# Full DLRM tower kernel in raw Bass: embedding gather, folded symmetric CIN weights, moment matmuls and the top MLP, with hand-placed semaphores

A Trainium2 kernel in raw Bass, reviewed for correctness before it was run.

## The reference

~~~python
import numpy as np
import jax
import jax.numpy as jnp
def _softmax(x, axis=-1):
    return jax.nn.softmax(x, axis=axis)
def _gelu(x):
    return jax.nn.gelu(x, approximate=True)
def _silu(x):
    return jax.nn.silu(x)
def _sigmoid(x):
    return jax.nn.sigmoid(x)
def _layernorm(x, axis=-1, eps=1e-05):
    m = jnp.mean(x, axis=axis, keepdims=True)
    v = jnp.var(x, axis=axis, keepdims=True)
    return (x - m) / jnp.sqrt(v + eps)
def _scatter_add(tgt, idx, src, axis=0):
    return tgt.at[idx].add(src)
def _segment_sum(src, seg, n):
    return jax.ops.segment_sum(src, seg, n)
kernel_name = 'mk_dlrm_tower_d1_rec_r8_26dc84'
def setup_inputs(seed: int=0):
    np.random.seed(seed)
    _w = jnp.asarray
    def _rec_inputs():
        import jax
        import jax.numpy as jnp
        _tk = jax.random.key(seed)
        dense_ctx = jax.random.normal(jax.random.fold_in(_tk, 190), (512, 16), jnp.float32)
        ids = jnp.stack([jax.random.randint(jax.random.fold_in(_tk, 200 + f), (512,), 0, v, jnp.int32) for f, v in enumerate([125000, 1250, 12500, 125000, 125000, 12500, 12500, 125000, 12500, 125000, 12500, 125000, 125000, 1250, 1000, 1250, 12500, 12500, 1250, 1250, 1000, 1000, 1000, 1250, 1250, 1250])], axis=1)
        tbl_0 = 0.05 * jax.random.normal(jax.random.fold_in(_tk, 500 + 0), (125000, 32), jnp.float32)
        tbl_1 = 0.05 * jax.random.normal(jax.random.fold_in(_tk, 500 + 1), (1250, 32), jnp.float32)
        tbl_2 = 0.05 * jax.random.normal(jax.random.fold_in(_tk, 500 + 2), (12500, 32), jnp.float32)
        tbl_3 = 0.05 * jax.random.normal(jax.random.fold_in(_tk, 500 + 3), (125000, 32), jnp.float32)
        tbl_4 = 0.05 * jax.random.normal(jax.random.fold_in(_tk, 500 + 4), (125000, 32), jnp.float32)
        tbl_5 = 0.05 * jax.random.normal(jax.random.fold_in(_tk, 500 + 5), (12500, 32), jnp.float32)
        tbl_6 = 0.05 * jax.random.normal(jax.random.fold_in(_tk, 500 + 6), (12500, 32), jnp.float32)
        tbl_7 = 0.05 * jax.random.normal(jax.random.fold_in(_tk, 500 + 7), (125000, 32), jnp.float32)
        tbl_8 = 0.05 * jax.random.normal(jax.random.fold_in(_tk, 500 + 8), (12500, 32), jnp.float32)
        tbl_9 = 0.05 * jax.random.normal(jax.random.fold_in(_tk, 500 + 9), (125000, 32), jnp.float32)
        tbl_10 = 0.05 * jax.random.normal(jax.random.fold_in(_tk, 500 + 10), (12500, 32), jnp.float32)
        tbl_11 = 0.05 * jax.random.normal(jax.random.fold_in(_tk, 500 + 11), (125000, 32), jnp.float32)
        tbl_12 = 0.05 * jax.random.normal(jax.random.fold_in(_tk, 500 + 12), (125000, 32), jnp.float32)
        tbl_13 = 0.05 * jax.random.normal(jax.random.fold_in(_tk, 500 + 13), (1250, 32), jnp.float32)
        tbl_14 = 0.05 * jax.random.normal(jax.random.fold_in(_tk, 500 + 14), (1000, 32), jnp.float32)
        tbl_15 = 0.05 * jax.random.normal(jax.random.fold_in(_tk, 500 + 15), (1250, 32), jnp.float32)
        tbl_16 = 0.05 * jax.random.normal(jax.random.fold_in(_tk, 500 + 16), (12500, 32), jnp.float32)
        tbl_17 = 0.05 * jax.random.normal(jax.random.fold_in(_tk, 500 + 17), (12500, 32), jnp.float32)
        tbl_18 = 0.05 * jax.random.normal(jax.random.fold_in(_tk, 500 + 18), (1250, 32), jnp.float32)
        tbl_19 = 0.05 * jax.random.normal(jax.random.fold_in(_tk, 500 + 19), (1250, 32), jnp.float32)
        tbl_20 = 0.05 * jax.random.normal(jax.random.fold_in(_tk, 500 + 20), (1000, 32), jnp.float32)
        tbl_21 = 0.05 * jax.random.normal(jax.random.fold_in(_tk, 500 + 21), (1000, 32), jnp.float32)
        tbl_22 = 0.05 * jax.random.normal(jax.random.fold_in(_tk, 500 + 22), (1000, 32), jnp.float32)
        tbl_23 = 0.05 * jax.random.normal(jax.random.fold_in(_tk, 500 + 23), (1250, 32), jnp.float32)
        tbl_24 = 0.05 * jax.random.normal(jax.random.fold_in(_tk, 500 + 24), (1250, 32), jnp.float32)
        tbl_25 = 0.05 * jax.random.normal(jax.random.fold_in(_tk, 500 + 25), (1250, 32), jnp.float32)
        _rk = jax.random.fold_in(_tk, 7)
        W_top1 = 0.0606339 * jax.random.normal(jax.random.fold_in(_tk, 801), (272, 512), jnp.float32)
        W_top2 = 0.0441942 * jax.random.normal(jax.random.fold_in(_tk, 802), (512, 256), jnp.float32)
        W_top3 = 0.0625 * jax.random.normal(jax.random.fold_in(_tk, 803), (256, 1), jnp.float32)
        b_top1 = jnp.zeros((512,), jnp.float32)
        b_top2 = jnp.zeros((256,), jnp.float32)
        return (dense_ctx, ids, tbl_0, tbl_1, tbl_2, tbl_3, tbl_4, tbl_5, tbl_6, tbl_7, tbl_8, tbl_9, tbl_10, tbl_11, tbl_12, tbl_13, tbl_14, tbl_15, tbl_16, tbl_17, tbl_18, tbl_19, tbl_20, tbl_21, tbl_22, tbl_23, tbl_24, tbl_25, W_top1, b_top1, W_top2, b_top2, W_top3)
    dense_ctx, ids, tbl_0, tbl_1, tbl_2, tbl_3, tbl_4, tbl_5, tbl_6, tbl_7, tbl_8, tbl_9, tbl_10, tbl_11, tbl_12, tbl_13, tbl_14, tbl_15, tbl_16, tbl_17, tbl_18, tbl_19, tbl_20, tbl_21, tbl_22, tbl_23, tbl_24, tbl_25, W_top1, b_top1, W_top2, b_top2, W_top3 = _rec_inputs()
    def _L0_rec_setup():
        import jax, jax.numpy as jnp
        import numpy as np
        M_FIELDS = 26
        H1 = 128
        H2 = 128
        BATCH = 256
        EMB_K = 32
        def _cin_layer(x_prev, x0, W, b):
            return jnp.einsum('bik,bjk,hij->bhk', x_prev, x0, W) + b[None, :, None]
        key = jax.random.key(seed)
        k0, k1, k2, k3, k4 = jax.random.split(key, 5)
        inputs = jax.random.normal(k0, (BATCH, M_FIELDS, EMB_K), dtype=jnp.float32)
        W1 = jax.random.normal(k1, (H1, M_FIELDS, M_FIELDS), dtype=jnp.float32) * 0.05
        b1 = jax.random.normal(k2, (H1,), dtype=jnp.float32) * 0.05
        W2 = jax.random.normal(k3, (H2, H1, M_FIELDS), dtype=jnp.float32) * 0.05
        b2 = jax.random.normal(k4, (H2,), dtype=jnp.float32) * 0.05
        return {'inputs': inputs, 'W1': W1, 'b1': b1, 'W2': W2, 'b2': b2}
    _L0_rec_all = _L0_rec_setup()
    _L0_rec_in = {k: v for k, v in _L0_rec_all.items() if k in ('W1', 'b1', 'W2', 'b2')}
    del _L0_rec_all
    return {'dense_ctx': dense_ctx, 'ids': ids, 'tbl_0': tbl_0, 'tbl_1': tbl_1, 'tbl_2': tbl_2, 'tbl_3': tbl_3, 'tbl_4': tbl_4, 'tbl_5': tbl_5, 'tbl_6': tbl_6, 'tbl_7': tbl_7, 'tbl_8': tbl_8, 'tbl_9': tbl_9, 'tbl_10': tbl_10, 'tbl_11': tbl_11, 'tbl_12': tbl_12, 'tbl_13': tbl_13, 'tbl_14': tbl_14, 'tbl_15': tbl_15, 'tbl_16': tbl_16, 'tbl_17': tbl_17, 'tbl_18': tbl_18, 'tbl_19': tbl_19, 'tbl_20': tbl_20, 'tbl_21': tbl_21, 'tbl_22': tbl_22, 'tbl_23': tbl_23, 'tbl_24': tbl_24, 'tbl_25': tbl_25, 'W_top1': W_top1, 'b_top1': b_top1, 'W_top2': W_top2, 'b_top2': b_top2, 'W_top3': W_top3, 'L0_rec_W1': _L0_rec_in['W1'], 'L0_rec_b1': _L0_rec_in['b1'], 'L0_rec_W2': _L0_rec_in['W2'], 'L0_rec_b2': _L0_rec_in['b2']}
def reference(dense_ctx, ids, tbl_0, tbl_1, tbl_2, tbl_3, tbl_4, tbl_5, tbl_6, tbl_7, tbl_8, tbl_9, tbl_10, tbl_11, tbl_12, tbl_13, tbl_14, tbl_15, tbl_16, tbl_17, tbl_18, tbl_19, tbl_20, tbl_21, tbl_22, tbl_23, tbl_24, tbl_25, W_top1, b_top1, W_top2, b_top2, W_top3, L0_rec_W1, L0_rec_b1, L0_rec_W2, L0_rec_b2):
    import jax
    import jax.numpy as jnp
    def _L0_rec_ref(inputs, W1, b1, W2, b2):
        import jax, jax.numpy as jnp
        import numpy as np
        M_FIELDS = 26
        H1 = 128
        H2 = 128
        BATCH = 256
        EMB_K = 32
        def _cin_layer(x_prev, x0, W, b):
            return jnp.einsum('bik,bjk,hij->bhk', x_prev, x0, W) + b[None, :, None]
        x1 = _cin_layer(inputs, inputs, W1, b1)
        x2 = _cin_layer(x1, inputs, W2, b2)
        res = jnp.concatenate([x1, x2], axis=1)
        return jnp.sum(res, axis=-1)
    e = jnp.stack([tbl_0[ids[:, 0]], tbl_1[ids[:, 1]], tbl_2[ids[:, 2]], tbl_3[ids[:, 3]], tbl_4[ids[:, 4]], tbl_5[ids[:, 5]], tbl_6[ids[:, 6]], tbl_7[ids[:, 7]], tbl_8[ids[:, 8]], tbl_9[ids[:, 9]], tbl_10[ids[:, 10]], tbl_11[ids[:, 11]], tbl_12[ids[:, 12]], tbl_13[ids[:, 13]], tbl_14[ids[:, 14]], tbl_15[ids[:, 15]], tbl_16[ids[:, 16]], tbl_17[ids[:, 17]], tbl_18[ids[:, 18]], tbl_19[ids[:, 19]], tbl_20[ids[:, 20]], tbl_21[ids[:, 21]], tbl_22[ids[:, 22]], tbl_23[ids[:, 23]], tbl_24[ids[:, 24]], tbl_25[ids[:, 25]]], axis=1)
    z = _L0_rec_ref(e, L0_rec_W1, L0_rec_b1, L0_rec_W2, L0_rec_b2)
    z = z.reshape(z.shape[0], -1)
    h = jnp.concatenate([z, dense_ctx], axis=1)
    h = jnp.maximum(h @ W_top1 + b_top1, 0.0)
    h = jnp.maximum(h @ W_top2 + b_top2, 0.0)
    y = h @ W_top3
    return y
_drawn_inputs = setup_inputs
def setup_inputs(seed=0):
    import zlib
    import numpy as np
    out = dict(_drawn_inputs(seed))
    spreads = {'b_top1': (0.0, 2.0), 'b_top2': (0.0, 0.8)}
    factors = {'tbl_0': 8.0,
     'tbl_1': 8.0,
     'tbl_2': 8.0,
     'tbl_3': 8.0,
     'tbl_4': 8.0,
     'tbl_5': 8.0,
     'tbl_6': 8.0,
     'tbl_7': 8.0,
     'tbl_8': 8.0,
     'tbl_9': 8.0,
     'tbl_10': 8.0,
     'tbl_11': 8.0,
     'tbl_12': 8.0,
     'tbl_13': 8.0,
     'tbl_14': 8.0,
     'tbl_15': 8.0,
     'tbl_16': 8.0,
     'tbl_17': 8.0,
     'tbl_18': 8.0,
     'tbl_19': 8.0,
     'tbl_20': 8.0,
     'tbl_21': 7.594,
     'tbl_22': 8.0,
     'tbl_23': 8.0,
     'tbl_24': 8.0,
     'tbl_25': 8.0,
     'L0_rec_W1': 8.0,
     'L0_rec_W2': 4.303,
     'dense_ctx': 6.586}
    for name, (base, spread) in spreads.items():
        noise = np.random.default_rng([zlib.crc32(name.encode()), seed]).standard_normal(out[name].shape)
        drawn = base * np.exp(spread * noise) if base else spread * noise
        out[name] = jnp.asarray(drawn.astype(out[name].dtype))
    for name, factor in factors.items():
        out[name] = (out[name] * factor).astype(out[name].dtype)
    return out
~~~

## The kernel

A first version; none has passed the check yet.

The kernel computes both CIN layers from third-order moments of the gathered embeddings, with a constant-one field carrying the biases. It folds W2·W1 once into per-field weights. Symmetry moves most A×B pair weights onto A-pair and B-pair rows, so the pair rows fit in two matmuls of 120 and 126 rows. Per tile of 128 examples, VectorE transposes the rows and forms pair products, TensorE contracts them with a block-diagonal field matrix, and ScalarE evacuates the moments. The z1/z2 sums and the three-layer MLP follow, and gathers for the next tile overlap with compute.

~~~python
import concourse.bass as bass
from concourse import mybir
from contextlib import ExitStack
B, F, K, H = 512, 26, 32, 128
P = 128
TILES = B // P
Q = P // K
CH = P // Q
NA, NB, NC = 15, 12, 4
ONE = F
NF = F + 1
DA, DB = NA // 2 + 1, NB // 2
PA = NA * DA
PB = NB * DB + NB // 2
RB = PB + NC * NB
PAIRS = PA + PB + NA * NB
CROSS = PA + PB
JB = NC - 1
CB = NF - JB
XA, XB = NC, NB - 1
NXA = NA - NC
WRAP_A, WRAP_B = DA - 1, DB - 1
EW = WRAP_A + NF + WRAP_B
D_IN, M1, M2 = 16, 512, 256
GC, EG = 8, 4
NG, NE = CH // GC, CH // EG
BANK = 512
def pair_columns():
    a = [(x, (x + s - WRAP_A) % NA) for s in range(DA) for x in range(NA)]
    b = [(NA + y, NA + (y + d) % NB) for d in range(DB) for y in range(NB)]
    b += [(NA + y, NA + y + DB) for y in range(NB // 2)]
    return a + b + [(x, NA + y) for x in range(NA) for y in range(NB)]
def one_row(b):
    return [set(p) for p in pair_columns()[PA:PA + PB]].index({NA + b, ONE})
def build(nc, ids, tables, w1_xy, w1_yx, w2, b2, dense, wt1, bt1, wt2, bt2, wt3, ident_in, out):
    fp32, i32 = mybir.dt.float32, mybir.dt.int32
    ALU, ACT = mybir.AluOpType, mybir.ActivationFunctionType
    ctx = ExitStack()
    with ctx:
        def sb(name, shape, dt=fp32):
            return ctx.enter_context(nc.sbuf_tensor(name, shape, dt))
        def sem(name):
            return ctx.enter_context(nc.semaphore(name))
        idx = sb("idx", [P, TILES, F], i32)
        rows = sb("rows", [P, F, K])
        ex = sb("ex", [P, CH, EW])
        bd = sb("bd", [P, CH, Q, NF])
        prod = sb("prod", [P, NG, GC, PA + RB])
        TA = sb("TA", [PA, NF, P])
        TB = sb("TB", [RB, CB, P])
        gram = sb("gram", [NXA * XB, P])
        w1a = sb("w1a", [H, PAIRS])
        w1b = sb("w1b", [H, PAIRS])
        w1s = sb("w1s", [H, PAIRS])
        w1x = sb("w1x", [H, NXA * XB])
        w2s = sb("w2s", [H, F, H])
        Fw = sb("Fw", [H, NF, PAIRS])
        wA = sb("wA", [PA, F, H])
        wB = sb("wB", [RB, NF - NC, H])
        v1 = sb("v1", [P, 3, H])
        ident = sb("identity", [P, P])
        b2s = sb("b2s", [H, 1])
        den = sb("den", [D_IN, B])
        t1 = sb("t1", [P, 3, M1])
        t2 = sb("t2", [P, M1 // P, M2])
        t3 = sb("t3", [P, M2 // P])
        c1 = sb("c1", [P, M1 // P])
        c2 = sb("c2", [P, M2 // P])
        Z = sb("Z", [P, 2, P])
        h1 = sb("h1", [P, M1 // P, P])
        h2 = sb("h2", [P, M2 // P, P])
        Y = sb("Y", [1, B])
        ps = [ctx.enter_context(nc.psum_tensor(f"ps{i}", [P, BANK], fp32)) for i in range(8)]
        psA, psB = ps[0:2], ps[2:4]
        psZ, psH1, psH2, psY = ps[4:8]
        ids_in, pairs_in, w2_in, top_in = sem("ids_in"), sem("pairs_in"), sem("w2_in"), sem("top_in")
        a_rows, b_rows = sem("a_rows_gathered"), sem("b_rows_gathered")
        a_taken, b_taken = sem("a_rows_transposed"), sem("b_rows_transposed")
        cleared, ones_set = sem("cleared"), sem("ones_set")
        w1_sum, w1_ready = sem("w1_summed"), sem("w1_ready")
        f_done, f_kept = sem("f_in_psum"), sem("f_in_sbuf")
        fold_step, w_folded = sem("fold_step"), sem("weights_folded")
        tr_done, tr_kept = sem("transposed_in_psum"), sem("transposed_in_sbuf")
        v_done, v_kept = sem("z1_weights_in_psum"), sem("z1_weights_in_sbuf")
        ex_step, bd_ready, prod_ready = sem("ex_step"), sem("bd_ready"), sem("prod_ready")
        mom_done, mom_kept = sem("moments_in_psum"), sem("moments_in_sbuf")
        gram_in = sem("gram_in")
        z_done, z_kept = sem("z_in_psum"), sem("z_in_sbuf")
        h1_done, h1_kept = sem("h1_in_psum"), sem("h1_in_sbuf")
        h2_done, h2_kept = sem("h2_in_psum"), sem("h2_in_sbuf")
        y_done, y_kept = sem("y_in_psum"), sem("y_in_sbuf")
        out_done = sem("out_written")
        NFE = F // 2
        NTR = (F + NF - NC + 3) // 4
        slots = [("A", j) for j in range(F)] + [("B", j) for j in range(NC, NF)]
        block = ctx.enter_context(nc.Block())
        @block.sync
        def _(sp):
            sp.dma_start(idx[:], ids.rearrange("(t p) f -> p t f", p=P)).then_inc(ids_in, 16)
            sp.dma_start(w1a[:], w1_xy).then_inc(pairs_in, 16)
            sp.dma_start(w1b[:], w1_yx).then_inc(pairs_in, 16)
            sp.dma_start(w2s[:, 0:NFE, :], w2[:, 0:NFE, :]).then_inc(w2_in, 16)
            sp.dma_start(w2s[:, NFE:F, :], w2[:, NFE:F, :]).then_inc(w2_in, 16)
            sp.dma_start(b2s[:], b2).then_inc(top_in, 16)
            sp.dma_start(ident[:], ident_in).then_inc(top_in, 16)
            sp.dma_start(den[:], dense).then_inc(top_in, 16)
            sp.dma_start(t1[:, 0:2, :], wt1[0:2 * P, :].rearrange("(s p) n -> p s n", p=P)).then_inc(top_in, 16)
            sp.dma_start(t1[0:D_IN, 2, :], wt1[2 * P:2 * P + D_IN, :]).then_inc(top_in, 16)
            sp.dma_start(t2[:], wt2.rearrange("(s p) n -> p s n", p=P)).then_inc(top_in, 16)
            sp.dma_start(t3[:], wt3).then_inc(top_in, 16)
            sp.dma_start(c1[:], bt1).then_inc(top_in, 16)
            sp.dma_start(c2[:], bt2).then_inc(top_in, 16)
            with sp.Fori(0, TILES) as t:
                sp.wait_ge(mom_kept, NE * t + NE)
                sp.wait_ge(z_done, 2 * t)
                for b in range(XB):
                    r = one_row(b)
                    sp.dma_start(gram[b * NXA:(b + 1) * NXA, :],
                                 TB[r:r + 1, XA - JB:XA - JB + NXA, :]).then_inc(gram_in, 16)
            sp.wait_ge(y_kept, TILES)
            sp.dma_start(out, Y[:]).then_inc(out_done, 16)
            sp.wait_ge(out_done, 16)
        @block.gpsimd
        def _(pool):
            pool.wait_ge(ids_in, 16)
            for t in range(TILES):
                for f in range(F):
                    if t > 0 and f == 0:
                        pool.wait_ge(a_taken, t)
                    if t > 0 and f == NA:
                        pool.wait_ge(b_taken, t)
                    nc.gpsimd.indirect_dma_start(
                        rows[:, f, :], None, tables[f],
                        bass.IndirectOffsetOnAxis(ap=idx[:, t, f:f + 1], axis=0),
                    ).then_inc(a_rows if f < NA else b_rows, 16)
        @block.vector
        def _(dve):
            nc.vector.memset(bd[:], 0.0).then_inc(cleared, 1)
            nc.vector.memset(ex[:, :, WRAP_A + ONE:WRAP_A + NF], 1.0).then_inc(ones_set, 1)
            nc.vector.memset(Fw[:, F:NF, :], 0.0)
            dve.wait_ge(cleared, 1)
            for q in range(Q):
                nc.vector.memset(bd[q * K:(q + 1) * K, :, q, ONE:NF], 1.0).then_inc(ones_set, 1)
            dve.wait_ge(pairs_in, 32)
            nc.vector.tensor_tensor(w1s[:], w1a[:], w1b[:], ALU.add).then_inc(w1_sum, 1)
            dve.wait_ge(w1_sum, 1)
            same = WRAP_A * NA
            nc.vector.tensor_copy(w1s[:, same:same + NA + NB], w1a[:, same:same + NA + NB]).then_inc(w1_ready, 1)
            nc.vector.tensor_copy(
                w1x[:].rearrange("h (b a) -> h b a", a=NXA),
                w1s[:, CROSS + NC * NB:PAIRS].rearrange("h (a b) -> h b a", b=NB)[:, 0:XB, :]).then_inc(w1_ready, 1)
            for j in range(1, F, 2):
                dve.wait_ge(f_done, j + 1)
                nc.vector.tensor_copy(Fw[:, j, :], ps[j % 8][:, 0:PAIRS]).then_inc(f_kept, 1)
            Fa = lambda j, c, n: Fw[:, j, c:c + n]
            dve.wait_ge(f_kept, F)
            dve.wait_ge(top_in, 9 * 16)
            def cross(j0, j1, dj, a0, a1, b0, b1):
                return Fw[:, j0:j1:dj, CROSS:PAIRS].rearrange("h j (a b) -> h j a b", b=NB)[:, :, a0:a1, b0:b1]
            def diagonal(n, j, dj, a, da, b, db, outer, n_outer):
                base = Fw[:, j:j + 1, CROSS + a * NB + b:CROSS + a * NB + b + 1]
                return base, dj * PAIRS + da * NB + db, outer, n_outer, n
            def view(start, steps):
                ap = Fw[:, :, :].rearrange("h j p -> h (j p)")[:, start:start + 1]
                return bass.AP(ap.tensor, ap.offset, [list(ap.ap[0])] + [[s, n] for s, n in steps])
            def add(dst, src, last=False):
                i = nc.vector.tensor_tensor(dst, dst, src, ALU.add)
                if last:
                    i.then_inc(fold_step, 1)
            def runs(shift, n, total):
                cut = [x for x in range(n) if (x + shift) % total == 0 and x > 0]
                edges = [0] + cut + [n]
                return [(x0, (x0 + shift) % total, x1 - x0) for x0, x1 in zip(edges, edges[1:])]
            for order in range(2):
                for s in range(DA):
                    if order and s == WRAP_A:
                        continue
                    for x, y, n in runs(s - WRAP_A, NA, NA):
                        j, a = (x, y) if order == 0 else (y, x)
                        add(view(NA * PAIRS + s * NA + x, [(PAIRS, NB), (1, n)]),
                            view(j * PAIRS + CROSS + a * NB, [(1, NB), (PAIRS + NB, n)]))
                for d in range(DB + 1):
                    if order and d == 0:
                        continue
                    for x, y, n in runs(d, NB if d < DB else NB // 2, NB):
                        j, b = (y, x) if order == 0 else (x, y)
                        add(view(NC * PAIRS + PA + d * NB + x, [(PAIRS, NXA), (1, n)]),
                            view((NA + j) * PAIRS + CROSS + NC * NB + b, [(NB, NXA), (PAIRS + 1, n)]))
                if order == 0:
                    for d in range(DB + 1):
                        for x, y, n in runs(d, NB if d < DB else NB // 2, NB):
                            add(view((NA + y) * PAIRS + CROSS + x, [(NB, NC), (PAIRS + 1, n)]),
                                view(PA + d * NB + x, [(PAIRS, NC), (1, n)]))
                    i = nc.vector.tensor_copy(Fw[:, F, PA + NB - 1:PA + NB], b2s[:])
                    i.then_inc(fold_step, 1)
                    dve.wait_ge(fold_step, 1)
            nc.vector.memset(Fw[:, NC:NA, CROSS:CROSS + NC * NB], 0.0).then_inc(w_folded, 1)
            with dve.Fori(0, TILES) as t:
                dve.wait_ge(a_rows, 16 * NA * t + 16 * NA)
                nc.vector.transpose(ex[:, :, WRAP_A:WRAP_A + NA].rearrange("p c f -> p f c"),
                                    rows[:, 0:NA, :]).then_inc(a_taken, 1)
                dve.wait_ge(b_rows, 16 * (F - NA) * t + 16 * (F - NA))
                nc.vector.transpose(ex[:, :, WRAP_A + NA:WRAP_A + F].rearrange("p c f -> p f c"),
                                    rows[:, NA:F, :]).then_inc(b_taken, 1)
                dve.wait_ge(a_taken, t + 1)
                dve.wait_ge(b_taken, t + 1)
                nc.vector.tensor_copy(ex[:, :, 0:WRAP_A], ex[:, :, NA:NA + WRAP_A])
                nc.vector.tensor_copy(ex[:, :, WRAP_A + NF:EW],
                                      ex[:, :, WRAP_A + NA:WRAP_A + NA + WRAP_B]).then_inc(ex_step, 1)
                dve.wait_ge(mom_done, NE * t)
                for q in range(Q):
                    part = slice(q * K, (q + 1) * K)
                    nc.vector.tensor_copy(bd[part, :, q, 0:F],
                                          ex[part, :, WRAP_A:WRAP_A + F]).then_inc(bd_ready, 1)
                dve.wait_ge(ex_step, t + 1)
                for g in range(NG):
                    c = slice(g * GC, (g + 1) * GC)
                    e = lambda start, steps: bass.AP(ex[:].tensor, ex[:, g * GC, start].offset,
                                                     [list(ex[:].ap[0]), [EW, GC]] + [list(s) for s in steps])
                    o = prod[:, g]
                    nc.vector.tensor_tensor(
                        o[:, :, 0:PA].rearrange("p c (d a) -> p c d a", a=NA),
                        e(WRAP_A, [(0, DA), (1, NA)]), e(0, [(1, DA), (1, NA)]), ALU.mult)
                    nc.vector.tensor_tensor(
                        o[:, :, PA:PA + DB * NB].rearrange("p c (d b) -> p c d b", b=NB),
                        e(WRAP_A + NA, [(0, DB), (1, NB)]), e(WRAP_A + NA, [(1, DB), (1, NB)]), ALU.mult)
                    nc.vector.tensor_tensor(
                        o[:, :, PA + DB * NB:PA + PB], ex[:, c, WRAP_A + NA:WRAP_A + NA + NB // 2],
                        ex[:, c, WRAP_A + NA + DB:WRAP_A + NA + NB], ALU.mult)
                    nc.vector.tensor_tensor(
                        o[:, :, PA + PB:PA + RB].rearrange("p c (a b) -> p c a b", b=NB),
                        e(WRAP_A, [(1, NC), (0, NB)]), e(WRAP_A + NA, [(0, NC), (1, NB)]),
                        ALU.mult).then_inc(prod_ready, 1)
        @block.scalar
        def _(act):
            for j in range(0, F, 2):
                act.wait_ge(f_done, j + 1)
                nc.scalar.copy(Fw[:, j, :], ps[j % 8][:, 0:PAIRS]).then_inc(f_kept, 1)
            for n in range(NTR):
                act.wait_ge(tr_done, n + 1)
                part = slots[4 * n:4 * n + 4]
                na = sum(k == "A" for k, _ in part)
                src = ps[4 + n % 4][:].rearrange("p (s h) -> p s h", h=H)
                if na:
                    i = nc.scalar.copy(wA[:, part[0][1]:part[0][1] + na, :], src[0:PA, 0:na, :])
                if na < len(part):
                    i = nc.scalar.copy(wB[:, part[na][1] - NC:part[-1][1] - NC + 1, :], src[0:RB, na:len(part), :])
                i.then_inc(tr_kept, 1)
            act.wait_ge(v_done, 1)
            for s, n in enumerate((PA, RB, NXA * XB)):
                i = nc.scalar.copy(v1[0:n, s, :], ps[3][0:n, s * H:(s + 1) * H])
            i.then_inc(v_kept, 1)
            act.wait_ge(top_in, 9 * 16)
            with act.Fori(0, TILES) as t:
                for k in range(NE):
                    act.wait_ge(mom_done, NE * t + (k + 1))
                    for src, cols, dst, n in ((psA[k % 2], NF, TA, PA), (psB[k % 2], CB, TB, RB)):
                        i = nc.scalar.copy(
                            dst[:].rearrange("p j (q c) -> p c q j", q=Q)[:, k * EG:(k + 1) * EG],
                            src[0:n, 0:EG * Q * cols].rearrange("p (c q j) -> p c q j", c=EG, q=Q))
                    i.then_inc(mom_kept, 1)
                for s in range(2):
                    act.wait_ge(z_done, 2 * t + (s + 1))
                    nc.scalar.copy(Z[:, 1 - s, :], psZ[:, (1 - s) * P:(2 - s) * P]).then_inc(z_kept, 1)
                act.wait_ge(h1_done, t + 1)
                for m in range(M1 // P):
                    i = nc.scalar.activation(h1[:, m, :], psH1[:, m * P:(m + 1) * P], ACT.Relu, bias=c1[:, m:m + 1])
                i.then_inc(h1_kept, 1)
                act.wait_ge(h2_done, t + 1)
                for m in range(M2 // P):
                    i = nc.scalar.activation(h2[:, m, :], psH2[:, m * P:(m + 1) * P], ACT.Relu, bias=c2[:, m:m + 1])
                i.then_inc(h2_kept, 1)
                act.wait_ge(y_done, t + 1)
                nc.scalar.copy(Y[:, bass.ds(t * P, P)], psY[0:1, 0:P]).then_inc(y_kept, 1)
        @block.tensor
        def _(pe):
            pe.wait_ge(w1_ready, 1)
            for j in range(F):
                if j == 0:
                    pe.wait_ge(w2_in, 32)
                if j >= 8:
                    pe.wait_ge(f_kept, 2 * ((j - 8) // 2) + 2)
                nc.tensor.matmul(ps[j % 8][:, 0:PAIRS], w2s[:, j, :], w1s[:],
                                 start=True, stop=True).then_inc(f_done, 1)
            pe.wait_ge(top_in, 9 * 16)
            pe.wait_ge(w1_ready, 2)
            pe.wait_ge(f_kept, F)
            nc.tensor.transpose(ps[3][0:PA, 0:H], w1s[:, 0:PA], ident[:])
            nc.tensor.transpose(ps[3][0:RB, H:2 * H], w1s[:, PA:PA + RB], ident[:])
            nc.tensor.transpose(ps[3][0:NXA * XB, 2 * H:3 * H], w1x[:], ident[:]).then_inc(v_done, 1)
            pe.wait_ge(w_folded, 1)
            for n in range(NTR):
                if n >= 4:
                    pe.wait_ge(tr_kept, n - 3)
                for s, (kind, j) in enumerate(slots[4 * n:4 * n + 4]):
                    c, m = (0, PA) if kind == "A" else (PA, RB)
                    i = nc.tensor.transpose(ps[4 + n % 4][0:m, s * H:(s + 1) * H], Fw[:, j, c:c + m], ident[:])
                i.then_inc(tr_done, 1)
            pe.wait_ge(v_kept, 1)
            pe.wait_ge(ones_set, 1 + Q)
            with pe.Fori(0, TILES) as t:
                pe.wait_ge(bd_ready, Q * t + Q)
                for k in range(NE):
                    if k * EG % GC == 0:
                        pe.wait_ge(prod_ready, NG * t + (k * EG // GC + 1))
                    pe.wait_ge(mom_kept, NE * t + max(0, k - 1))
                    for e in range(EG):
                        c = k * EG + e
                        w = prod[:, c // GC, c % GC, :]
                        nc.tensor.matmul(psA[k % 2][0:PA, e * Q * NF:(e + 1) * Q * NF], w[:, 0:PA],
                                         bd[:, c, :, :], start=True, stop=True)
                        i = nc.tensor.matmul(psB[k % 2][0:RB, e * Q * CB:(e + 1) * Q * CB], w[:, PA:PA + RB],
                                             bd[:, c, :, JB:NF], start=True, stop=True)
                    i.then_inc(mom_done, 1)
                pe.wait_ge(mom_kept, NE * t + NE)
                pe.wait_ge(z_kept, 2 * t)
                for n, (kind, j) in enumerate(slots):
                    w, x = (wA[:, j, :], TA[:, j, :]) if kind == "A" else (wB[:, j - NC, :], TB[:, j - JB, :])
                    i = nc.tensor.matmul(psZ[:, P:2 * P], w, x, start=(n == 0), stop=(n == len(slots) - 1))
                i.then_inc(z_done, 1)
                nc.tensor.matmul(psZ[:, 0:P], v1[0:PA, 0, :], TA[:, ONE, :], start=True, stop=False)
                nc.tensor.matmul(psZ[:, 0:P], v1[0:RB, 1, :], TB[:, ONE - JB, :], start=False, stop=False)
                pe.wait_ge(gram_in, 16 * XB * t + 16 * XB)
                nc.tensor.matmul(psZ[:, 0:P], v1[0:NXA * XB, 2, :], gram[:], start=False,
                                 stop=True).then_inc(z_done, 1)
                pe.wait_ge(z_kept, 2 * t + 2)
                for m in range(M1 // P):
                    o, cols = psH1[:, m * P:(m + 1) * P], slice(m * P, (m + 1) * P)
                    nc.tensor.matmul(o, t1[:, 1, cols], Z[:, 1, :], start=True, stop=False)
                    nc.tensor.matmul(o, t1[:, 0, cols], Z[:, 0, :], start=False, stop=False)
                    i = nc.tensor.matmul(o, t1[0:D_IN, 2, cols], den[:, bass.ds(t * P, P)], start=False, stop=True)
                i.then_inc(h1_done, 1)
                pe.wait_ge(h1_kept, t + 1)
                for m in range(M2 // P):
                    for s in range(M1 // P):
                        i = nc.tensor.matmul(psH2[:, m * P:(m + 1) * P], t2[:, s, m * P:(m + 1) * P], h1[:, s, :],
                                             start=(s == 0), stop=(s == M1 // P - 1))
                i.then_inc(h2_done, 1)
                pe.wait_ge(h2_kept, t + 1)
                for s in range(M2 // P):
                    i = nc.tensor.matmul(psY[0:1, 0:P], t3[:, s:s + 1], h2[:, s, :],
                                         start=(s == 0), stop=(s == M2 // P - 1))
                i.then_inc(y_done, 1)
def kernel(**inputs):
    import numpy as np
    import concourse.bacc as bacc
    from concourse.bass_utils import run_bass_kernel_spmd
    a = {k: np.asarray(v) for k, v in inputs.items()}
    w1, b1 = a["L0_rec_W1"], a["L0_rec_b1"]
    padded = np.zeros((H, NF, NF), w1.dtype)
    padded[:, :F, :F] = w1
    padded[:, F, F] = b1
    x, y = np.array(pair_columns()).T
    arrays = {
        "ids": np.ascontiguousarray(a["ids"]),
        "w1_xy": np.ascontiguousarray(padded[:, x, y]),
        "w1_yx": np.ascontiguousarray(padded[:, y, x]),
        "w2": np.ascontiguousarray(a["L0_rec_W2"].transpose(1, 2, 0)),
        "b2": np.ascontiguousarray(a["L0_rec_b2"].reshape(H, 1)),
        "dense": np.ascontiguousarray(a["dense_ctx"].T),
        "wt1": np.ascontiguousarray(a["W_top1"]),
        "bt1": np.ascontiguousarray(a["b_top1"].reshape(M1 // P, P).T),
        "wt2": np.ascontiguousarray(a["W_top2"]),
        "bt2": np.ascontiguousarray(a["b_top2"].reshape(M2 // P, P).T),
        "wt3": np.ascontiguousarray(a["W_top3"].reshape(M2 // P, P).T),
        "ident": np.eye(P, dtype=np.float32),
    }
    for f in range(F):
        arrays[f"tbl_{f}"] = np.ascontiguousarray(a[f"tbl_{f}"])
    nc = bacc.Bacc("TRN2", target_bir_lowering=False, num_devices=1)
    ap = {n: nc.dram_tensor(n, v.shape, mybir.dt.from_np(v.dtype), kind="ExternalInput").ap() for n, v in arrays.items()}
    out = nc.dram_tensor("y", (1, B), mybir.dt.float32, kind="ExternalOutput").ap()
    build(nc, ap["ids"], [ap[f"tbl_{f}"] for f in range(F)], ap["w1_xy"], ap["w1_yx"], ap["w2"], ap["b2"],
          ap["dense"], ap["wt1"], ap["bt1"], ap["wt2"], ap["bt2"], ap["wt3"], ap["ident"], out)
    r = run_bass_kernel_spmd(nc, [arrays], core_ids=[0])
    return r.results[0]["y"].reshape(B, 1)
~~~

## The check

The check is the build for the chip, then a run in the instruction-level simulator with its race detector on. The run must end, and the outputs must be finite and agree with the reference within bounds. The ways it can end:

A. it passes
B. a data race: two accesses to the same memory (SBUF, PSUM or DRAM) that nothing orders, a PSUM bank conflict among them
C. a semaphore race: a wait that different increments can meet, or an increment or clear that is not ordered with a wait and can change what the wait sees
D. deadlock or hang: instructions wait on each other for ever, whether the build finds the cycle, the simulator stops, or the run times out
E. NaN or inf turns up in an output or on the way
F. wrong values: finite, but they differ from the reference by more than the check allows
G. a read of memory that was never written or still holds another tile's data, or an access out of bounds
H. the build refuses the kernel: no space, an operand or instruction that the hardware rules do not allow, or a check of the builder such as low-precision accumulation
I. the chip stops the program with an error

## The review, before the run

**Sizes.** PA=120, PB=78, RB=126, PAIRS=378, CROSS=198, EW=39. SBUF comes to about 185 KB per partition, which fits. PSUM is eight one-bank tensors. The widest moment output is 4·4·27=432 columns, under 512.

**Fold algebra, safe.**
- `runs` gives contiguous pieces. Both orders cover each off-diagonal pair once, and the diagonal is skipped in the second order.
- `Fw[26, A pairs]` has no "A" slot, but it receives only weights of (x, ONE) pairs. Those are zero because `padded` holds only `b1` at [F,F].
- `b2` multiplies the (1,1,1) moment, which is 32, as the reference requires.
- Cross rows x<4 for j=4..14 are zeroed after being moved.

**Layouts, safe.** The wrap copies give field p+8 at position p and B index 0..4 at 34..38. The largest index read is 38. Gram row b·11+a matches `w1x`. Every byte of `ex`, `bd`, `Fw` and `gram` that is read has been written.

**VectorE after itself.** Read-after-write and write-after-write hazards have waits: `cleared`, `w1_sum`, `f_kept >= F`, `fold_step`, `a_taken`/`b_taken`, `ex_step`, `mom_done`. Only write-after-read on `ex` and `Fw` relies on engine order.

**Tile-loop reuse, safe.**
- `rows` is protected by `a_taken`/`b_taken`.
- `bd` and `prod` are protected by `mom_done >= NE*t`.
- `TA`/`TB` are protected because ScalarE passes both `z_done` waits first. The second follows `gram_in`, so the gram DMAs are finished too.
- `gram` is protected by `z_done >= 2*t`.
- `psY` is protected through the next tile's `mom_kept`.

**DMA totals, safe.** `top_in` is 9·16, `pairs_in` and `w2_in` are 32, and `gram_in` is 176 per tile. Each wait needs every increment issued so far. `a_rows` and `b_rows` cannot run ahead, because the next gathers wait on the transposes.

**Deadlock.** ScalarE drains all 13 transpose groups before `v_done`, and TensorE asks for `v_kept` after them. No cycle was found.

**Doubtful place 1: `f_kept`.** Two engines increment it. ScalarE does so for even j, and VectorE for odd j with `nc.vector.tensor_copy(Fw[:, j, :], ps[j % 8][:, 0:PAIRS]).then_inc(f_kept, 1)`.

TensorE recycles a bank on `pe.wait_ge(f_kept, 2 * ((j - 8) // 2) + 2)`. For j=8 the value is 2, intended to mean "j=0 and j=1 are out".

Nothing orders the two engines' increments. VectorE needs only `f_done` 2 and 4 for j=1 and j=3, and TensorE can reach `f_done` 8 with no `f_kept` at all. So 2 can be met by j=1 and j=3 while ScalarE still reads `ps[0]`, and matmul 8 then overwrites it.

It can equally be met by j=0 and j=2, which leaves `ps[1]` exposed to matmul 9. The same holds for thresholds 4 to 18. Only `f_kept >= F` is unambiguous. The copies probably keep pace with the fp32 matmuls, so values may come out right, but the count does not identify its increments. This is the earliest weak point in the run.

**Doubtful place 2: `psZ`.** z2 goes to `psZ[:, P:2*P]` and raises `z_done`. ScalarE then copies that half while TensorE immediately issues `nc.tensor.matmul(psZ[:, 0:P], v1[0:PA, 0, :], TA[:, ONE, :], start=True, stop=False)`.

Both halves lie in one 2 KiB bank on the same partitions. The Trainium skill's PSUM page says a TensorE write and a ScalarE access to one bank and quadrant collide even at disjoint columns. No wait on `z_kept` stands between the two groups. This is a second real fault, but it comes later in the run.

**Build risks.** The gram DMA pairs [11,128] with [1,11,128]. Moment matmuls pair a 2-D output with a 3-D moving operand. The VectorE transpose writes a strided 3-D view. Element counts agree, and no pattern exceeds three free dimensions.

**Numerics.** Everything is fp32, with no delicate cancellation seen.

Least trusted: the mixed-engine `f_kept` count, then the shared `psZ` bank.

A 0.06, B 0.36, C 0.43, D 0.01, E 0.01, F 0.03, G 0.02, H 0.08, I 0.00

Forecast: C

## The result

The version failed with a semaphore race.

~~~text
SemaphoreRace: Activation (I-580) increments semaphore 113:f_in_sbuf from 2 to 3 and is not ordered after PE (I-725)'s wait for it >= 2, which can be met by DVE (I-432) (incremented it to 2) and also by this update: on hardware the wait may pass after either.
~~~

## The repair

A later version passed the same check. Against the failing version:

~~~diff
--- before.py
+++ after.py
@@ -25,6 +25,7 @@
 GC, EG = 8, 4
 NG, NE = CH // GC, CH // EG
 BANK = 512
+FREE = 1
 def pair_columns():
     a = [(x, (x + s - WRAP_A) % NA) for s in range(DA) for x in range(NA)]
     b = [(NA + y, NA + (y + d) % NB) for d in range(DB) for y in range(NB)]
@@ -72,13 +73,16 @@
         Y = sb("Y", [1, B])
         ps = [ctx.enter_context(nc.psum_tensor(f"ps{i}", [P, BANK], fp32)) for i in range(8)]
         psA, psB = ps[0:2], ps[2:4]
-        psZ, psH1, psH2, psY = ps[4:8]
+        psZ = ps[5], ps[4]
+        psH1, psH2 = ps[6:8]
+        psY = psH2[0:1, M2:M2 + P]
         ids_in, pairs_in, w2_in, top_in = sem("ids_in"), sem("pairs_in"), sem("w2_in"), sem("top_in")
         a_rows, b_rows = sem("a_rows_gathered"), sem("b_rows_gathered")
         a_taken, b_taken = sem("a_rows_transposed"), sem("b_rows_transposed")
         cleared, ones_set = sem("cleared"), sem("ones_set")
         w1_sum, w1_ready = sem("w1_summed"), sem("w1_ready")
-        f_done, f_kept = sem("f_in_psum"), sem("f_in_sbuf")
+        f_done = sem("f_in_psum")
+        f_kept = [sem("even_f_in_sbuf"), sem("odd_f_in_sbuf")]
         fold_step, w_folded = sem("fold_step"), sem("weights_folded")
         tr_done, tr_kept = sem("transposed_in_psum"), sem("transposed_in_sbuf")
         v_done, v_kept = sem("z1_weights_in_psum"), sem("z1_weights_in_sbuf")
@@ -110,9 +114,9 @@
             sp.dma_start(t3[:], wt3).then_inc(top_in, 16)
             sp.dma_start(c1[:], bt1).then_inc(top_in, 16)
             sp.dma_start(c2[:], bt2).then_inc(top_in, 16)
-            with sp.Fori(0, TILES) as t:
-                sp.wait_ge(mom_kept, NE * t + NE)
-                sp.wait_ge(z_done, 2 * t)
+            with sp.Fori(FREE + NE, FREE + NE * TILES + 1, NE) as count:
+                sp.wait_ge(mom_kept, count)
+                sp.wait_ge(z_kept, count)
                 for b in range(XB):
                     r = one_row(b)
                     sp.dma_start(gram[b * NXA:(b + 1) * NXA, :],
@@ -151,9 +155,10 @@
                 w1s[:, CROSS + NC * NB:PAIRS].rearrange("h (a b) -> h b a", b=NB)[:, 0:XB, :]).then_inc(w1_ready, 1)
             for j in range(1, F, 2):
                 dve.wait_ge(f_done, j + 1)
-                nc.vector.tensor_copy(Fw[:, j, :], ps[j % 8][:, 0:PAIRS]).then_inc(f_kept, 1)
+                nc.vector.tensor_copy(Fw[:, j, :], ps[j % 8][:, 0:PAIRS]).then_inc(f_kept[j % 2], 1)
             Fa = lambda j, c, n: Fw[:, j, c:c + n]
-            dve.wait_ge(f_kept, F)
+            dve.wait_ge(f_kept[0], NFE)
+            dve.wait_ge(f_kept[1], NFE)
             dve.wait_ge(top_in, 9 * 16)
             def cross(j0, j1, dj, a0, a1, b0, b1):
                 return Fw[:, j0:j1:dj, CROSS:PAIRS].rearrange("h j (a b) -> h j a b", b=NB)[:, :, a0:a1, b0:b1]
@@ -185,7 +190,8 @@
                     for x, y, n in runs(d, NB if d < DB else NB // 2, NB):
                         j, b = (y, x) if order == 0 else (x, y)
                         add(view(NC * PAIRS + PA + d * NB + x, [(PAIRS, NXA), (1, n)]),
-                            view((NA + j) * PAIRS + CROSS + NC * NB + b, [(NB, NXA), (PAIRS + 1, n)]))
+                            view((NA + j) * PAIRS + CROSS + NC * NB + b, [(NB, NXA), (PAIRS + 1, n)]),
+                            last=order == 1 and d == DB)
                 if order == 0:
                     for d in range(DB + 1):
                         for x, y, n in runs(d, NB if d < DB else NB // 2, NB):
@@ -194,6 +200,7 @@
                     i = nc.vector.tensor_copy(Fw[:, F, PA + NB - 1:PA + NB], b2s[:])
                     i.then_inc(fold_step, 1)
                     dve.wait_ge(fold_step, 1)
+            dve.wait_ge(fold_step, 2)
             nc.vector.memset(Fw[:, NC:NA, CROSS:CROSS + NC * NB], 0.0).then_inc(w_folded, 1)
             with dve.Fori(0, TILES) as t:
                 dve.wait_ge(a_rows, 16 * NA * t + 16 * NA)
@@ -207,7 +214,7 @@
                 nc.vector.tensor_copy(ex[:, :, 0:WRAP_A], ex[:, :, NA:NA + WRAP_A])
                 nc.vector.tensor_copy(ex[:, :, WRAP_A + NF:EW],
                                       ex[:, :, WRAP_A + NA:WRAP_A + NA + WRAP_B]).then_inc(ex_step, 1)
-                dve.wait_ge(mom_done, NE * t)
+                dve.wait_ge(mom_done, NE * t + FREE)
                 for q in range(Q):
                     part = slice(q * K, (q + 1) * K)
                     nc.vector.tensor_copy(bd[part, :, q, 0:F],
@@ -231,11 +238,13 @@
                         o[:, :, PA + PB:PA + RB].rearrange("p c (a b) -> p c a b", b=NB),
                         e(WRAP_A, [(1, NC), (0, NB)]), e(WRAP_A + NA, [(0, NC), (1, NB)]),
                         ALU.mult).then_inc(prod_ready, 1)
+                dve.wait_ge(bd_ready, Q * t + Q)
+                dve.wait_ge(prod_ready, NG * t + NG)
         @block.scalar
         def _(act):
             for j in range(0, F, 2):
                 act.wait_ge(f_done, j + 1)
-                nc.scalar.copy(Fw[:, j, :], ps[j % 8][:, 0:PAIRS]).then_inc(f_kept, 1)
+                nc.scalar.copy(Fw[:, j, :], ps[j % 8][:, 0:PAIRS]).then_inc(f_kept[j % 2], 1)
             for n in range(NTR):
                 act.wait_ge(tr_done, n + 1)
                 part = slots[4 * n:4 * n + 4]
@@ -249,11 +258,11 @@
             act.wait_ge(v_done, 1)
             for s, n in enumerate((PA, RB, NXA * XB)):
                 i = nc.scalar.copy(v1[0:n, s, :], ps[3][0:n, s * H:(s + 1) * H])
-            i.then_inc(v_kept, 1)
+                i.then_inc((mom_kept, z_kept, v_kept)[s], (FREE, FREE + NE, 1)[s])
             act.wait_ge(top_in, 9 * 16)
             with act.Fori(0, TILES) as t:
                 for k in range(NE):
-                    act.wait_ge(mom_done, NE * t + (k + 1))
+                    act.wait_ge(mom_done, NE * t + (k + 1 + FREE))
                     for src, cols, dst, n in ((psA[k % 2], NF, TA, PA), (psB[k % 2], CB, TB, RB)):
                         i = nc.scalar.copy(
                             dst[:].rearrange("p j (q c) -> p c q j", q=Q)[:, k * EG:(k + 1) * EG],
@@ -261,7 +270,7 @@
                     i.then_inc(mom_kept, 1)
                 for s in range(2):
                     act.wait_ge(z_done, 2 * t + (s + 1))
-                    nc.scalar.copy(Z[:, 1 - s, :], psZ[:, (1 - s) * P:(2 - s) * P]).then_inc(z_kept, 1)
+                    nc.scalar.copy(Z[:, 1 - s, :], psZ[1 - s][:, 0:P]).then_inc(z_kept, NE // 2)
                 act.wait_ge(h1_done, t + 1)
                 for m in range(M1 // P):
                     i = nc.scalar.activation(h1[:, m, :], psH1[:, m * P:(m + 1) * P], ACT.Relu, bias=c1[:, m:m + 1])
@@ -271,7 +280,7 @@
                     i = nc.scalar.activation(h2[:, m, :], psH2[:, m * P:(m + 1) * P], ACT.Relu, bias=c2[:, m:m + 1])
                 i.then_inc(h2_kept, 1)
                 act.wait_ge(y_done, t + 1)
-                nc.scalar.copy(Y[:, bass.ds(t * P, P)], psY[0:1, 0:P]).then_inc(y_kept, 1)
+                nc.scalar.copy(Y[:, bass.ds(t * P, P)], psY).then_inc(y_kept, 1)
         @block.tensor
         def _(pe):
             pe.wait_ge(w1_ready, 1)
@@ -279,13 +288,15 @@
                 if j == 0:
                     pe.wait_ge(w2_in, 32)
                 if j >= 8:
-                    pe.wait_ge(f_kept, 2 * ((j - 8) // 2) + 2)
+                    pe.wait_ge(f_kept[j % 2], (j - 8) // 2 + 1)
                 nc.tensor.matmul(ps[j % 8][:, 0:PAIRS], w2s[:, j, :], w1s[:],
                                  start=True, stop=True).then_inc(f_done, 1)
             pe.wait_ge(top_in, 9 * 16)
             pe.wait_ge(w1_ready, 2)
-            pe.wait_ge(f_kept, F)
-            nc.tensor.transpose(ps[3][0:PA, 0:H], w1s[:, 0:PA], ident[:])
+            pe.wait_ge(f_kept[0], NFE)
+            pe.wait_ge(f_kept[1], NFE)
+            nc.tensor.transpose(ps[3][0:PA, 0:H], w1s[:, 0:PA],
+                                ident[:]).then_inc(mom_done, FREE)
             nc.tensor.transpose(ps[3][0:RB, H:2 * H], w1s[:, PA:PA + RB], ident[:])
             nc.tensor.transpose(ps[3][0:NXA * XB, 2 * H:3 * H], w1x[:], ident[:]).then_inc(v_done, 1)
             pe.wait_ge(w_folded, 1)
@@ -303,7 +314,7 @@
                 for k in range(NE):
                     if k * EG % GC == 0:
                         pe.wait_ge(prod_ready, NG * t + (k * EG // GC + 1))
-                    pe.wait_ge(mom_kept, NE * t + max(0, k - 1))
+                    pe.wait_ge(mom_kept, NE * t + (FREE + max(0, k - 1)))
                     for e in range(EG):
                         c = k * EG + e
                         w = prod[:, c // GC, c % GC, :]
@@ -312,18 +323,18 @@
                         i = nc.tensor.matmul(psB[k % 2][0:RB, e * Q * CB:(e + 1) * Q * CB], w[:, PA:PA + RB],
                                              bd[:, c, :, JB:NF], start=True, stop=True)
                     i.then_inc(mom_done, 1)
-                pe.wait_ge(mom_kept, NE * t + NE)
-                pe.wait_ge(z_kept, 2 * t)
+                pe.wait_ge(mom_kept, NE * t + (FREE + NE))
+                pe.wait_ge(z_kept, NE * t + (FREE + NE))
                 for n, (kind, j) in enumerate(slots):
                     w, x = (wA[:, j, :], TA[:, j, :]) if kind == "A" else (wB[:, j - NC, :], TB[:, j - JB, :])
-                    i = nc.tensor.matmul(psZ[:, P:2 * P], w, x, start=(n == 0), stop=(n == len(slots) - 1))
+                    i = nc.tensor.matmul(psZ[1][:, 0:P], w, x, start=(n == 0), stop=(n == len(slots) - 1))
                 i.then_inc(z_done, 1)
-                nc.tensor.matmul(psZ[:, 0:P], v1[0:PA, 0, :], TA[:, ONE, :], start=True, stop=False)
-                nc.tensor.matmul(psZ[:, 0:P], v1[0:RB, 1, :], TB[:, ONE - JB, :], start=False, stop=False)
+                nc.tensor.matmul(psZ[0][:, 0:P], v1[0:PA, 0, :], TA[:, ONE, :], start=True, stop=False)
+                nc.tensor.matmul(psZ[0][:, 0:P], v1[0:RB, 1, :], TB[:, ONE - JB, :], start=False, stop=False)
                 pe.wait_ge(gram_in, 16 * XB * t + 16 * XB)
-                nc.tensor.matmul(psZ[:, 0:P], v1[0:NXA * XB, 2, :], gram[:], start=False,
+                nc.tensor.matmul(psZ[0][:, 0:P], v1[0:NXA * XB, 2, :], gram[:], start=False,
                                  stop=True).then_inc(z_done, 1)
-                pe.wait_ge(z_kept, 2 * t + 2)
+                pe.wait_ge(z_kept, NE * t + (FREE + 2 * NE))
                 for m in range(M1 // P):
                     o, cols = psH1[:, m * P:(m + 1) * P], slice(m * P, (m + 1) * P)
                     nc.tensor.matmul(o, t1[:, 1, cols], Z[:, 1, :], start=True, stop=False)
@@ -338,7 +349,7 @@
                 i.then_inc(h2_done, 1)
                 pe.wait_ge(h2_kept, t + 1)
                 for s in range(M2 // P):
-                    i = nc.tensor.matmul(psY[0:1, 0:P], t3[:, s:s + 1], h2[:, s, :],
+                    i = nc.tensor.matmul(psY, t3[:, s:s + 1], h2[:, s, :],
                                          start=(s == 0), stop=(s == M2 // P - 1))
                 i.then_inc(y_done, 1)
 def kernel(**inputs):
~~~

## Which parts matter

Each of these was run through the same check:

- only the part of the repair at lines 264 to 282 (from `nc.scalar.copy(Z[:, 1 - s, :], psZ[:, (1 - s) * P:(2 - s) * P]).then_i`) of the failing version: was refused by the build ("IndexError: too many indices for AP: access pattern is 1-dimensional, but 2 were indexed /   line 373, in kernel: build(nc, ap["ids"], [ap[f"tbl_{f}"] for f in range(F)], ap["w1_xy"], ap["w1_yx"], ap["w2"], ap["b2"], /   line 234, in build: @block.scalar")
- the repair without its part at lines 197 to 234 (from `nc.vector.memset(Fw[:, NC:NA, CROSS:CROSS + NC * NB], 0.0).then_inc(w_`) of the failing version: failed with a data race ("RaceCondition: Single-core race (core 0) / WRITE(Fw) without proper synchronization with prior op READ(Fw) which is DVE instruction #64, but this WRITE is only synchronized with DVE instructions through #63. / Prior Instruction I-495 : DVE TensorTensor wait:S[fold_step]>=1 out=[dt.float32@Fw_set+5670:[[10206, 128], [378, 12], [1, 7]]] in=[dt.float32@Fw_set+5670:[[10206, 128], [378, 12], [1, 7]], dt.float32@Fw_set+3222:[[10206, 128], [1, 12], [390, 7]]] op=AluOpType.add ")

## Why

`f_kept` was one semaphore with two incrementing engines. ScalarE raised it for even j with `nc.scalar.copy(Fw[:, j, :], ps[j % 8][:, 0:PAIRS]).then_inc(f_kept, 1)`. VectorE raised it for odd j with the matching `tensor_copy`. Each engine waits only for its own `f_done` value, so no line makes the two sequences of increments keep step with each other.

TensorE reuses the eight banks on `pe.wait_ge(f_kept, 2 * ((j - 8) // 2) + 2)`. For j=8 and for j=9 that value is 2. It was meant to say that the copies of j=0 and j=1 are out of `ps[0]` and `ps[1]`. A sum of 2 can equally come from j=0 and j=2, or from j=1 and j=3.

The message is this case. In the run a VectorE increment brought the count to 2. The next ScalarE increment took it from 2 to 3, and nothing places it after TensorE's wait. Had ScalarE's increment landed first, it could have been the one that met the wait. The message does not show which of the two waits for 2 is I-725, nor which j the two copies belong to. The thresholds 4 to 18 have the same weakness. `f_kept >= F` does not, because 26 is the total.

The repair makes `f_kept` a pair. Both copies use `.then_inc(f_kept[j % 2], 1)`, and the reuse wait becomes `pe.wait_ge(f_kept[j % 2], (j - 8) // 2 + 1)`. Each semaphore now has one engine, which increments in program order. For j=8 the even count must reach 1, which is the copy of j=0. For j=9 the odd count must reach 1, which is the copy of j=1. For j=24 the even count must reach 9, which is the copy of j=16 out of `ps[0]`. The two full waits become `NFE` = 13 on each semaphore. This is a cure, because the wait now names the copy that frees the bank. No run isolates these lines; the claim rests on the message, the code and the pass of the whole repair.

Another part cures a separate fault. Without lines 197 to 234 the check reports a data race on `Fw`. The first add of the fold's second order (source offset 3222 = 8·378 + 198, j=8, a=0) reads rows 8 to 14. The closing `nc.vector.memset(Fw[:, NC:NA, CROSS:CROSS + NC * NB], 0.0)` overwrites some of those columns. The failing version waits on `fold_step` only between the two orders. The repair adds `dve.wait_ge(fold_step, 2)`, with its increment from `last=order == 1 and d == DB`. The failing version stopped on `f_kept` before reporting this race.

The other run, only lines 264 to 282, stopped with an IndexError. It indexes `psZ[1 - s]` while `psZ` is still one tensor, so it says nothing about the semaphore.

Giving z1 and z2 their own banks removes the sharing of `psZ` between a ScalarE read and a TensorE write. It has nothing to do with `f_kept`. The `FREE` offsets, the new `z_kept` step, the changed waits on SyncE and the `bd_ready`/`prod_ready` waits at the end of VectorE's loop have nothing to do with it either. No run shows which of these the check needs.

## On a chip

Harm is possible but depends on timing: if the wait passes on the other engine's copies, a matmul can overwrite a bank that ScalarE or VectorE has not finished reading, and `Fw` then takes wrong weights. The Trainium skill's PSUM page says a write and a read that overlap in time on one bank and quadrant raise a collision error (status 1004) and mostly spoil the read. Whether the copies would ever lag that far is not shown.

## The review in hindsight

The forecast was right. The deciding step was "Nothing orders the two engines' increments", followed by working out that 2 can be met by j=1 and j=3 or by j=0 and j=2. The tool's message is that argument with the two engines named.

A run shows one flaw in the review. Under "VectorE after itself" it noted that "Only write-after-read on `ex` and `Fw` relies on engine order" and moved on as if engine order were enough. The run without lines 197 to 234 shows that the check refuses exactly that for `Fw`.

The code showed it before any run. `add` takes a `last` argument that no call passes, and nothing stands between the second order's adds and the memset that writes over their sources. It lies later in the run than the `f_kept` waits, and the check stopped on `f_kept`, so the letter was unaffected.

The `psZ` bank was called a real fault. The repair does separate the banks, but no run isolates it.

## What to carry to other kernels

When two engines increment one semaphore, list every set of increments that can reach each waited value. If a wait short of the total is meant to name particular copies, give each engine its own semaphore, so that a count of copies that finish in program order stands for a known one. DMAs in flight together do not finish in order even when one engine issues them, so this does not carry over to them. Check in-place work on one engine as well: a write over bytes that an earlier instruction of the same engine reads needed its own wait here, and queue order did not satisfy the race detector. A first error can hide further ones, so finish the list of suspicions after finding one.
